# A change to a kernel

A Trainium2 kernel in raw Bass. Each change is traced through the code before it is run; then its result is given, and at the end why.

## The inputs

From the reference program:

~~~python
kernel_name = 'mk_adaln_ffn_d2_seqx_r8_3f1e5d'
~~~

The reference program's inputs, by name, type and shape:

~~~text
x: float32 [64, 32, 512]
itok_B_78_3631: int32 [64]
itok_B_2_6: int32 [64]
L0_cond_log_dt: float32 [32]
L0_cond_C: float32 [32, 64, 2]
L0_cond_log_A_real: float32 [32, 64]
L0_cond_A_imag: float32 [32, 64]
L0_cond_D: float32 [32]
L0_ffn_w1: float32 [1792, 512]
L0_ffn_w1_scale: float32 [14, 4]
L0_ffn_w3: float32 [1792, 512]
L0_ffn_w3_scale: float32 [14, 4]
L0_ffn_w2: float32 [512, 1792]
L0_ffn_w2_scale: float32 [4, 14]
L1_cond_W_gate: float32 [1376, 512]
L1_cond_W_up: float32 [1376, 512]
L1_cond_W_down: float32 [512, 1376]
L1_cond_A_gate: float32 [1, 16, 16, 512]
L1_cond_B_gate: float32 [1, 16, 1376, 16]
L1_cond_A_up: float32 [1, 16, 16, 512]
L1_cond_B_up: float32 [1, 16, 1376, 16]
L1_cond_A_down: float32 [1, 16, 16, 1376]
L1_cond_B_down: float32 [1, 16, 512, 16]
L1_ffn_W: float32 [512, 512]
L1_ffn_b: float32 [512]
~~~

## The kernel

This version passes the check below. Parts that the changes do not touch are left out, as marked.

~~~python
from contextlib import ExitStack
import numpy as np
import concourse.bass as bass
from concourse import mybir
F32 = mybir.dt.float32
F32R = mybir.dt.float32r
BF16 = mybir.dt.bfloat16
I32 = mybir.dt.int32
ALU = mybir.AluOpType
ACT = mybir.ActivationFunctionType
AX = mybir.AxisListType
P = 128
BATCH, HEADS, L = 64, 32, 512
TOK = BATCH * HEADS
KB = L // P
NT = 4
TT = TOK // NT
HPT = HEADS // NT
# ... lines 19 to 27 left out
GT = GB * HEADS
NSTATE = 64
NA, NB = 16, 32
KROW = L + P
YD, GD = 3, 4
ON_VECTOR = (3, 7, 11, 13, 15)
MAGIC = float(3 << 22)
LN2_HI, LN2_LO = 0.693359375, -2.12194440e-4
# ... lines 36 to 41 stand in the diff
    shape[dim] = n
    return ap.to_broadcast(shape)
def build(nc, x_t, par, d_row, length, idx, w0, sc0, w1, tab_a, tab_l, tab_bd, wq, bias, rowbase, out):
    with ExitStack() as top:
        scope = [top]
        def sb(name, shape, dt=F32):
            return scope[0].enter_context(nc.sbuf_tensor(name, shape, dt))
        def sem(name):
            return top.enter_context(nc.semaphore(name))
        krev = [nc.dram_tensor(n, (HEADS, KROW), F32, kind="Internal").ap() for n in ("krev_hi", "krev_lo")]
        ps_gu = [top.enter_context(nc.psum_tensor(f"ps_gu{i}", [P, 512], F32))[:] for i in range(3)]
        ps_d = top.enter_context(nc.psum_tensor("ps_d", [P, 4, 512], F32))
        ps_t = top.enter_context(nc.psum_tensor("ps_t", [P, 512], F32))
# ... lines 55 to 67 left out
        a_hi = sb("a_hi", [P, KB, TOK], F32R)
        a_lo = sb("a_lo", [P, KB, TOK], F32R)
        gu_hi = sb("gu_hi", [P, 2, 2, KB, P], F32R)
# ... lines 71 to 75 left out
        dn_hi = sb("dn_hi", [P, 2, L], F32R)
        dn_lo = sb("dn_lo", [P, 2, L], F32R)
        raw = sb("raw", [P, 2, 3, L])
        with ExitStack() as state_space:
            scope[0] = state_space
            par_sb = sb("par_sb", [P, 4, HEADS])
            e3 = sb("e3", [P, 3, HEADS])
            sm = [sb(f"sm{i}", [P, HEADS]) for i in range(8)]
            nri = sb("nri", [P, 2, HEADS])
# ... lines 85 to 91 stand in the diff
        scope[0] = top
        s_act = sb("s_act", [P, 2, TT])
        h_hi = sb("h_hi", [P, 2, TT], F32R)
        h_lo = sb("h_lo", [P, 2, TT], F32R)
# ... lines 96 to 107 left out
        s_chain = sem("s_chain")
# ... lines 109 to 111 left out
            if not (isinstance(n, int) and n == 0):
                eng.wait_ge(s, n)
        def mm3(pe, out_ap, st_hi, st_lo, mv_hi, mv_lo, start, stop, skip=False):
            pe.matmul(out_ap, st_hi, mv_hi, start=start, stop=False, skip_group_check=skip)
# ... lines 116 to 121 stand in the diff
        s_sc0, s_xh, s_xl = sem("s_sc0"), sem("s_xh"), sem("s_xl")
        s_grid, s_sin, s_theta, s_trig, s_sf, s_kp, s_kh, s_kl, s_kz = (sem(n) for n in (
            "s_grid", "s_sin", "s_theta", "s_trig", "s_sf", "s_kp", "s_kh", "s_kl", "s_kz"))
        s_kw = [sem(f"s_kw{t}") for t in range(NT)]
        s_step, s_pw, s_mag, s_plink, s_den = (sem(n) for n in ("s_step", "s_pw", "s_mag", "s_plink", "s_den"))
        s_raw0, s_wsc, s_whg, s_wlg, s_whd, s_wld = ([sem(f"{n}{f}") for f in range(2)] for n in (
            "s_raw0_", "s_wsc", "s_whg", "s_wlg", "s_whd", "s_wld"))
        s_conv, s_cmul, s_yhi, s_ylo = sem("s_conv"), sem("s_cmul"), sem("s_yhi"), sem("s_ylo")
        s_g, s_u, s_silu, s_mul, s_hh, s_hl, s_d = ([sem(f"{n}{f}") for f in range(2)] for n in (
            "s_g", "s_u", "s_silu", "s_mul", "s_hh", "s_hl", "s_d"))
        s_ev, s_evk, s_x1h, s_x1l = sem("s_ev"), sem("s_evk"), sem("s_x1h"), sem("s_x1l")
        s_wall, s_wsum, v_zero = sem("s_wall"), sem("s_wsum"), sem("v_zero")
        c_a, c_tr, c_ah, c_al, c_tp, c_tm, c_th, c_tl = ([sem(f"{n}{i}") for i in range(2)] for n in (
            "c_a", "c_tr", "c_ah", "c_al", "c_tp", "c_tm", "c_th", "c_tl"))
        r_l, r_lt, r_turn = sem("r_l"), sem("r_lt"), sem("r_turn")
        r_bh, r_bl, r_bl0, r_adh, r_adl = sem("r_bh"), sem("r_bl"), sem("r_bl0"), sem("r_adh"), sem("r_adl")
        r_tdm, r_tdh, r_tdl = sem("r_tdm"), sem("r_tdh"), sem("r_tdl")
        r_bd, r_bdh, r_bdl, q_bd = sem("r_bd"), sem("r_bdh"), sem("r_bdl"), sem("q_bd")
        q_td, q_tev = sem("q_td"), sem("q_tev")
        e_b, e_cc, e_qm, e_wp, e_wm, e_wq, e_ss, e_am, e_rt, e_cl, e_qb, e_tp, e_qt = (sem(n) for n in (
            "e_b", "e_cc", "e_qm", "e_wp", "e_wm", "e_wq", "e_ss", "e_am", "e_rt", "e_cl", "e_qb", "e_tp", "e_qt"))
        e_w = [sem(f"e_w{i}") for i in range(2)]
        e_zf, e_xs, e_xt, e_y, e_yb, e_gb, e_op, e_od, e_out = (sem(n) for n in (
            "e_zf", "e_xs", "e_xt", "e_y", "e_yb", "e_gb", "e_op", "e_od", "e_out"))
        ss, am, ra, cc, dq = (sb(n, [P, NSUB]) for n in ("ss", "am", "ra", "cc", "dq"))
        with ExitStack() as layer0:
            scope[0] = layer0
            scale0 = sb("scale0", [P, NF0, 12])
            cmask = sb("cmask", [P, KB, BATCH])
            toep_hi = sb("toep_hi", [P, HPT, L], F32R)
            toep_lo = sb("toep_lo", [P, HPT, L], F32R)
            with ExitStack() as lengths:
                scope[0] = lengths
                len_i = sb("len_i", [P, BATCH], I32)
                len_f = sb("len_f", [P, BATCH])
                pos = sb("pos", [P, KB, BATCH])
# ... lines 158 to 163 stand in the diff
            pow2 = sb("pow2", [P, 9])
            lgrid = sb("lgrid", [P, 64])
            shift = sb("shift", [P, 64])
            dm = sb("dm", [1, 2, HPT, NB])
            onehot = sb("onehot", [1, NA])
            zero = sb("zero", [HEADS, P])
            k_hi = sb("k_hi", [NA, 2, HPT, NB], F32R)
            k_lo = sb("k_lo", [NA, 2, HPT, NB], F32R)
            with ExitStack() as tables:
                scope[0] = tables
                theta = sb("theta", [P, HPT, 64])
                trig = sb("trig", [P, 2, HPT, 64])
# ... lines 176 to 184 left out
        pk = ps_d[0:NA, :, 0:HPT * NB].rearrange("a t (h b) -> a t h b", b=NB)
        a_hi4, a_lo4, acc4 = by_head(a_hi), by_head(a_lo), by_head(acc)
        x1b4 = x1b[:].rearrange("p k (b h) -> p k h b", h=HEADS)
        conv_bank = (ps_t[:], ps_gu[2])
# ... lines 189 to 240 left out
            return lr_raw[:, :, f * 2 * P:(f + 1) * 2 * P]
        def gather(pool, dst, table, group):
            return pool.indirect_dma_start(out=dst, out_offset=None, in_=table,
                                           in_offset=bass.IndirectOffsetOnAxis(ap=group, axis=0))
# ... lines 245 to 253 stand in the diff
                sp.dma_start(scale0[:].rearrange("p f c -> p (f c)"),
                             bass.AP(tensor=sc0.tensor, offset=0, ap=[[0, P], [1, NF0 * 12]])).then_inc(s_sc0, 16)
                for f in range(2):
                    sp.dma_start(raw[:, f].rearrange("p a n -> p (a n)"), w0[f]).then_inc(s_raw0[f], 16)
                sp.wait_ge(s_grid, 1)
                for i in range(2):
                    sp.dma_start(krev[i][:, L:KROW], zero[:]).then_inc(s_kz, 16)
# ... lines 261 to 280 stand in the diff
                for t in range(2, NT):
                    sp.dma_start(x_tile(acc, t), x_tile(x_t, t)).then_inc(s_x[t], 16)
                def weights(c):
                    for f in range(2):
                        sp.wait_ge(s_wlg[f], c)
                        sp.wait_ge(s_wld[f], c)
                        sp.dma_start(raw[:, f].rearrange("p a n -> p (a n)"),
                                     w0[bass.ds(c * 2 + f, 1)].rearrange("a p n -> p (a n)")).then_inc(s_raw0[f], 16)
                weights(1)
                sp.dma_start(rowb[:], rowbase).then_inc(s_rb, 16)
                with nc.allow_non_contiguous_dma(reason="512 small integers"):
                    for b in range(GB):
                        sp.dma_start(ixr[b * RANK:(b + 1) * RANK, :],
                                     bass.AP(tensor=idx.tensor, offset=b, ap=[[0, RANK], [GB, NG]])).then_inc(s_ix, 16)
# ... lines 295 to 297 left out
                sp.wait_ge(s_sf, 3 * NT)
# ... lines 299 to 301 left out
                for f in range(2):
                    sp.wait_ge(s_wlg[f], NC0)
                    sp.wait_ge(s_wld[f], NC0)
                    sp.dma_start(raw[:, f].rearrange("p a n -> p (a n)"), w1[f]).then_inc(s_raw0[f], 16)
                with sp.Fori(NC0, CL) as c:
                    for f in range(2):
                        sp.wait_ge(s_wlg[f], c + 1)
                        sp.wait_ge(s_wld[f], c + 1)
                        sp.dma_start(raw[:, f].rearrange("p a n -> p (a n)"),
                                     w1[bass.ds(c * 2 + (2 + f - 2 * NC0), 1)].rearrange("a p n -> p (a n)")).then_inc(s_raw0[f], 16)
# ... lines 312 to 319 left out
                sp.dma_start(bias_sb, bass.AP(tensor=bias.tensor, offset=0, ap=[[0, P], [1, L]])).then_inc(e_b, 16)
# ... lines 321 to 325 left out
            def _(pool):
# ... lines 327 to 330 left out
                pool.memset(shift[:], 0.0).then_inc(s_plink, 1)
                for k in range(9):
                    pool.memset(pow2[:, k:k + 1], float(1 << k))
                pool.memset(zero[:], 0.0).then_inc(s_grid, 1)
                pool.memset(dm[:], 0.0)
                pool.memset(onehot[:], 0.0).then_inc(s_grid, 1)
                pool_chain[0] += 1
                pool.wait_ge(s_plink, pool_chain[0])
                pool.memset(shift[:, 0:NA], 0.25)
                pool.memset(shift[0:64, 2 * NA:64], 0.25).then_inc(s_plink, 1)
                pool_chain[0] += 1
                pool.iota(pos[:], [[P, KB], [0, BATCH]], base=P - 1, channel_multiplier=-1,
                          allow_small_or_imprecise_dtypes=True).then_inc(s_grid, 1)
                def link(ins):
# ... lines 345 to 368 stand in the diff
                    if t >= 2:
                        pool.wait_ge(s_sf, 3 * (t - 1))
                    pool.memset(mg[:, :, NA - 1:NA], 1.0)
                    link(pool.memset(mg[:, :, NA + NB - 1:NA + NB], 1.0))
                    for e, first, doublings in ((NA + NB, 0, 5), (NA, 5, 4)):
                        for k in range(doublings):
                            n = 1 << k
# ... lines 376 to 392 stand in the diff
                lm = lmask[:].rearrange("p (b h) -> p b h", h=HEADS)
                pool.affine_select(out=lm, in_=lm, compare_op=ALU.is_ge, fill=0.0, base=0,
                                   pattern=[[-RANK, GB], [0, HEADS]], channel_multiplier=1).then_inc(s_grid, 1)
                pool.wait_ge(s_grid, 5)
                pool.affine_select(out=lm, in_=lm, compare_op=ALU.is_ge, fill=0.0, base=RANK - 1,
                                   pattern=[[RANK, GB], [0, HEADS]], channel_multiplier=-1).then_inc(s_grid, 1)
# ... lines 399 to 406 left out
                pool.tensor_scalar(ixr[:], ixr[:], float(RANK), 0.0, ALU.mult, ALU.add).then_inc(r_row, 1)
                pool.wait_ge(r_row, 1)
                pool.tensor_tensor(rows0[:], ixr[:], rowb[:], ALU.add).then_inc(r_row, 1)
                pool.tensor_tensor(rows[:], ixr[:], rowb[:], ALU.add).then_inc(r_row, 1)
# ... lines 411 to 448 left out
                def x_sums(first, end):
                    for s in range(first, end):
# ... lines 451 to 455 left out
                        pool.tensor_tensor(x_sum[s % 3].rearrange("p (k n) -> p k n", k=KB), a_hi[:, :, sl].bitcast(F32),
                                           a_lo[:, :, sl].bitcast(F32), ALU.add).then_inc(e_xs, 1)
# ... lines 458 to 468 left out
                for s in range(NSUB):
# ... lines 470 to 473 left out
                    pool.tensor_tensor(z[:, s], z[:, s], gb[:, s % GD], ALU.add).then_inc(e_op, 1)
            @block.tensor
            def _(pe):
                def state_sums(t):
                    pe.wait_ge(s_sf, 3 * (t + 1))
                    pe.matmul(pk[:, t], onehot[:], dm[:, t % 2], start=True, stop=True)
                    for h in range(HPT):
# ... lines 481 to 491 stand in the diff
                        if q == 1 and t:
                            pe.wait_ge(s_silu[1], t)
                        for i in range(2):
                            hh = 2 * q + i
                            for d in range(KB):
                                lags = slice(L - P * (d + 1), L - P * d)
                                h = t * HPT + hh
                                last = mm3(pe, bank[:, i, d:KB, :], toep_hi[:, hh, lags], toep_lo[:, hh, lags],
                                           a_hi4[:, 0:KB - d, h, :], a_lo4[:, 0:KB - d, h, :],
                                           start=(d == 0), stop=True, skip=True)
                        last.then_inc(s_conv, 1)
                def chunk(c, first, last_chunk):
                    for t in range(NT):
                        m = c * NT + t
                        if first:
                            pe.wait_ge(s_ylo, 4 * (t + 1))
                        for f in range(2):
# ... lines 509 to 518 left out
                                pe.wait_ge(s_silu[0], m + 1)
                            elif not (first and t == 0):
                                pe.wait_ge(s_mul[0], m)
                            for k in range(KB):
                                mv = (a_hi[:, k, t * TT:(t + 1) * TT], a_lo[:, k, t * TT:(t + 1) * TT])
# ... lines 524 to 536 stand in the diff
                            if t == 0:
                                pe.wait_ge(s_wld[f], c + 1)
                            pe.wait_ge(s_hl[f], m + 1)
                            if f == 0 and not (first and t == 0):
                                pe.wait_ge(s_ev, m)
                            for k in range(KB):
                                last = mm3(pe, ps_d[:, k], dn_hi[:, f, k * P:(k + 1) * P], dn_lo[:, f, k * P:(k + 1) * P],
                                           h_hi[:, f], h_lo[:, f], start=(f == 0), stop=(f == 1), skip=True)
                            last.then_inc(s_d[f], 1)
                def first_group(u):
# ... lines 547 to 551 left out
                        pe.wait_ge(s_silu[1], M1)
                    for j in range(2 * KB):
                        last = pe.transpose(first_bank[u][j // KB][:, (j % KB) * P:(j % KB + 1) * P],
                                            ar_raw[:, u, j * P:(j + 1) * P], ident_f[:])
# ... lines 556 to 562 stand in the diff
                    chunk(c, False, False)
                chunk(NC0 - 1, False, True)
                def transposes(u, n):
                    pe.wait_ge(c_a[u], n * 16 + 16)
# ... lines 567 to 570 left out
                def pair(i, last_pair):
                    for u in range(2):
                        first = isinstance(i, int) and i == 0
# ... lines 574 to 735 left out
                x_rows(3)
                products(3, 7)
                quantised(3)
                products(7, NSUB)
# ... lines 740 to 747 stand in the diff
                        act.wait_ge(s_sf, 3 * (t - 1))
                    act.activation(trig[:, t % 2], theta[:], ACT.Sin, scale=TWO_PI).then_inc(s_trig, 1)
                def x_high(t):
                    act.wait_ge(s_x[t], 16)
# ... lines 752 to 781 stand in the diff
                        for f in range(2):
                            act.wait_ge(s_g[f], m + 1)
                            if not (first and t == 0):
                                act.wait_ge(s_hl[f], m)
                            act.activation(s_act[:, f], ps_gu[G_BANK[f]], ACT.Silu).then_inc(s_silu[f], 1)
                            act.wait_ge(s_mul[f], m + 1)
                            if not (first and t == 0):
                                act.wait_ge(s_d[f], m)
                            act.activation(h_hi[:, f], s_act[:, f], ACT.Copy).then_inc(s_hh[f], 1)
                            if t == NT - 1:
                                if last_chunk:
                                    act.wait_ge(s_raw0[f], 16 * (NC0 + 1))
                                else:
                                    act.wait_ge(s_wsc[f], c + 2)
                                act.wait_ge(s_u[f], m + 1)
# ... lines 797 to 805 stand in the diff
                        if last_chunk and t == NT - 1:
                            for u in range(2):
                                act.wait_ge(c_tr[u], 1)
                                for w in range(2):
                                    ins = act.activation(ar_hi[:, u, w * KB:(w + 1) * KB].rearrange("p k n -> p (k n)"),
                                                         first_bank[u][w], ACT.Copy)
                                ins.then_inc(c_ah[u], 1)
                        if t == NT - 1:
                            for f in range(2):
                                act.wait_ge(s_d[f], m + 1)
                                act.activation(dn_hi[:, f], raw[:, f, 2], ACT.Copy).then_inc(s_whd[f], 1)
# ... lines 817 to 820 left out
                def x1_high(g):
                    act.activation(x_group(a_hi, g), x_group(x1b, g), ACT.Copy).then_inc(s_x1h, 1)
# ... lines 823 to 826 left out
                def split(u, n):
                    act.wait_ge(c_tr[u], n + 1)
                    past(act, c_tp[u], n)
                    act.activation(ar_hi[:, u].rearrange("p k n -> p (k n)"), a_bank[u], ACT.Copy).then_inc(c_ah[u], 1)
                def pair(i, last_pair):
                    for u in range(2):
                        first = isinstance(i, int) and i == 0
# ... lines 834 to 836 left out
                        act.activation(t_hi[:, :, bass.ds(i * (2 * GT) + u * GT, GT)],
                                       tm[:, u].rearrange("p (a n) -> p a n", a=2), ACT.Copy).then_inc(c_th[u], 1)
                        if not last_pair:
                            at = bass.ds(i * (2 * GT) + (2 + u) * GT, GT)
                            act.activation(a_hi[:, :, at], x1b[:, :, at], ACT.Copy).then_inc(s_x1h, 1)
# ... lines 842 to 978 left out
            def _(dve):
                def link(ins):
                    chain[0] += 1
                    ins.then_inc(s_chain, 1)
                    dve.wait_ge(s_chain, chain[0])
                def ts(o, i, a, b, op0, op1=None):
                    link(dve.tensor_scalar(o, i, a, b, op0, op1) if op1 is not None
                         else dve.tensor_scalar(o, i, a, None, op0))
                def tt(o, i, j, op):
                    link(dve.tensor_tensor(o, i, j, op))
                def stt(o, i, s, j, op0, op1):
                    link(dve.scalar_tensor_tensor(out=o, in0=i, scalar=s, in1=j, op0=op0, op1=op1))
                def exp32(o, i, n):
                    xc, k, r, p = (t[:, 0:n] for t in tmp)
                    ki = kint[:, 0:n]
                    ts(xc, i, -87.0, 88.0, ALU.max, ALU.min)
                    ts(k, xc, LOG2E, MAGIC, ALU.mult, ALU.add)
                    ts(k, k, MAGIC, None, ALU.subtract)
                    stt(r, k, -LN2_HI, xc, ALU.mult, ALU.add)
                    stt(r, k, -LN2_LO, r, ALU.mult, ALU.add)
                    ts(p, r, 1.0 / 5040, None, ALU.mult)
                    for c in (1.0 / 720, 1.0 / 120, 1.0 / 24, 1.0 / 6, 0.5, 1.0):
# ... lines 1001 to 1017 stand in the diff
                scale_1 = kint[:, 0:HEADS].bitcast(F32)
                tt(t0, tmp[3][:, 0:HEADS], scale_1, ALU.mult)
                stt(em, scale_1, -1.0, t0, ALU.add, ALU.add)
                dve.wait_ge(s_den, 1)
                link(dve.reciprocal(den, den))
                dve.wait_ge(s_sin, 2)
                sn, sh = trig_small[0], trig_small[1]
# ... lines 1025 to 1038 left out
                def state_tables(t):
                    hs = slice(t * HPT, (t + 1) * HPT)
                    tg, mg, st, fm = trig[:, t % 2], mag[:, t % 2], S[:, t % 2], Fm[:, t % 2]
                    dve.wait_ge(s_trig, t + 1)
                    if t >= 2:
                        dve.wait_ge(s_kp, t - 1)
                    tt(st, bc(c1[:, hs], 2, NA), tg[:, :, 0:NA], ALU.mult)
                    tt(S2[:], bc(c2[:, hs], 2, NA), tg[:, :, NA:2 * NA], ALU.mult)
                    tt(st, st, S2[:], ALU.add)
                    dve.wait_ge(s_mag, t + 1)
                    dve.tensor_tensor(st, st, mg[:, :, 0:NA], ALU.mult).then_inc(s_sf, 1)
# ... lines 1050 to 1058 stand in the diff
                    dve.tensor_tensor(x_tile(a_lo, t), x_tile(acc, t), x_tile(a_hi, t).bitcast(F32), ALU.subtract).then_inc(s_xl, 1)
# ... lines 1060 to 1084 stand in the diff
                    j = 4 * t + q
                    h0 = t * HPT + 2 * q
                    dve.wait_ge(s_yhi, j + 1)
# ... lines 1088 to 1105 stand in the diff
                    dve.tensor_tensor(x_group(a_lo, g), x_group(x1b, g), x_group(a_hi, g).bitcast(F32),
                                      ALU.subtract).then_inc(s_x1l, 1)
                def chunk(c, first, last_chunk):
                    for t in range(NT):
                        m = c * NT + t
                        for f in range(2):
                            dve.wait_ge(s_u[f], m + 1)
                            dve.wait_ge(s_silu[f], m + 1)
                            dve.tensor_tensor(s_act[:, f], s_act[:, f], ps_gu[U_BANK[f]], ALU.mult).then_inc(s_mul[f], 1)
                            dve.wait_ge(s_hh[f], m + 1)
                            if not (first and t == 0):
                                dve.wait_ge(s_d[f], m)
                            dve.tensor_tensor(h_lo[:, f], s_act[:, f], h_hi[:, f].bitcast(F32), ALU.subtract).then_inc(s_hl[f], 1)
                            if t == NT - 1:
                                dve.wait_ge(s_whg[f], c + 2)
                                dve.tensor_tensor(gu_lo[:, f].rearrange("p a k n -> p (a k n)"),
# ... lines 1122 to 1130 stand in the diff
                            x_low(t + 2)
                        if t == 1 and not last_chunk:
                            for f in range(2):
                                dve.wait_ge(s_raw0[f], c * 16 + 32)
                                w = raw[:, f].rearrange("p a (k n) -> p (a k) n", n=P)
                                sc = scale0[:, bass.ds(c * 2 + (2 + f), 1)].rearrange("p a c -> p (a c)")
                                dve.tensor_tensor(w, w, bc(sc, 2, P), ALU.mult).then_inc(s_wsc[f], 1)
                        if last_chunk and t == NT - 1:
                            for u in range(2):
                                dve.wait_ge(c_ah[u], 1)
                                for w in range(2):
                                    sl = slice(w * KB, (w + 1) * KB)
                                    ins = dve.tensor_tensor(ar_lo[:, u, sl].rearrange("p k n -> p (k n)"), first_bank[u][w],
# ... lines 1144 to 1147 left out
                        hs = slice(t * HPT, (t + 1) * HPT)
                        if last_chunk and t == NT - 1:
                            for b, n in ((0, GB), (GB, GB), (2 * GB, BATCH - 2 * GB)):
                                sl = slice(b, b + n)
                                dve.tensor_tensor(x1b4[:, :, hs, sl], acc4[:, :, hs, sl], ps_heads[:, :, :, sl],
                                                  ALU.add).then_inc(s_evk if n == GB else s_ev, 1)
# ... lines 1154 to 1156 left out
                        elif last_chunk:
                            dve.tensor_tensor(x1b4[:, :, hs], acc4[:, :, hs], ps_heads, ALU.add).then_inc(s_ev, 1)
                        else:
                            dve.tensor_tensor(x_tile(acc, t), x_tile(acc, t), ps_d[:], ALU.add).then_inc(s_ev, 1)
                        if t == NT - 1:
                            for f in range(2):
# ... lines 1163 to 1170 stand in the diff
                dve.wait_ge(s_id, 2)
                dve.tensor_copy(ident_b[:], ident_f[:]).then_inc(s_id, 1)
                dve.wait_ge(s_wall, 16)
                dve.tensor_reduce(wsum[:], w_all[:], AX.X, ALU.add, apply_absolute_value=True).then_inc(s_wsum, 1)
# ... lines 1175 to 1177 left out
                def split(u, n):
                    dve.wait_ge(c_ah[u], n + 1)
                    dve.tensor_tensor(ar_lo[:, u].rearrange("p k n -> p (k n)"), a_bank[u],
                                      ar_hi[:, u].rearrange("p k n -> p (k n)").bitcast(F32), ALU.subtract).then_inc(c_al[u], 1)
                def pair(i, last_pair):
                    for u in range(2):
                        first = isinstance(i, int) and i == 0
# ... lines 1185 to 1188 left out
                        dve.tensor_tensor(tm[:, u].rearrange("p (a n) -> p a n", a=2), t_bank[u],
                                          bc(lmask[:], 1, 2), ALU.mult).then_inc(c_tm[u], 1)
                        dve.wait_ge(c_th[u], i + 1)
                        at = bass.ds(i * (2 * GT) + u * GT, GT)
                        dve.tensor_tensor(t_lo[:, :, at], tm[:, u].rearrange("p (a n) -> p a n", a=2),
                                          t_hi[:, :, at].bitcast(F32), ALU.subtract).then_inc(c_tl[u], 1)
                        if not last_pair:
                            ahead = bass.ds(i * (2 * GT) + (2 + u) * GT, GT)
                            dve.wait_ge(s_x1h, 2 * i + (u + 3))
                            dve.tensor_tensor(a_lo[:, :, ahead], x1b[:, :, ahead], a_hi[:, :, ahead].bitcast(F32),
                                              ALU.subtract).then_inc(s_x1l, 1)
# ... lines 1200 to 1203 left out
                def link(ins):
                    chain[0] += 1
                    ins.then_inc(s_chain, 1)
                    dve.wait_ge(s_chain, chain[0])
# ... lines 1208 to 1220 left out
                def td_add(t, r):
                    dve.wait_ge(q_td, r + 2)
                    ts = td[:, t * TT:(t + 1) * TT]
                    dve.tensor_tensor(ts, ts, ps_t[:], ALU.add).then_inc(q_tev, 1)
                def b_split(n):
                    for f in range(2):
                        dve.wait_ge(r_bh, n + f + 1)
                        ins = dve.tensor_tensor(b_lo[:, f], b_rows(f), b_hi[:, f].bitcast(F32), ALU.subtract)
# ... lines 1229 to 1410 left out
~~~

## The check

Each version is built for the chip and then run in the instruction-level simulator with its race detector on. The run must end, and the outputs must be finite and agree with the reference within bounds. A version can fail by a data race, a semaphore race, a deadlock, NaN or inf, wrong values, a read of memory that it has not written, or a refusal by the build. The simulator fills memory that was never written with NaN and refuses most reads of bytes that still belong to an earlier tile. The race detector takes semaphore waits and drains, with what follows from them, as order. Queue order serves between TensorE's matmuls and transposes, except in the row-tile case below; on another engine it does not order a compute instruction's write after an earlier compute instruction's read, whatever the distance. It also counts as data races, when nothing orders them, two engines on one PSUM bank and 32-partition quadrant, reads included; two matmuls from different row tiles of one tiling mode into one bank and quadrant; and two Pool instructions in which different Q7 cores both read or both write the same 16 partitions, the cores being counted from each operand's start partition. A wait on an engine's compute instruction covers its earlier compute instructions. Most reads of SBUF or PSUM bytes last written under another tensor's name are refused, padding included.

## Change 1, to the kernel above

~~~diff
--- before.py
+++ after.py
@@ -36,6 +36,7 @@
 LOG2E = 1.4426950408889634
 TWO_PI = 6.283185
 EPS = 1e-5
+BUSY = 14
 def bc(ap, dim, n):
     ap = ap.unsqueeze(dim)
     shape = list(ap.shape)
@@ -85,7 +86,6 @@
             wri = sb("wri", [P, 2, HEADS])
             prod = sb("prod", [P, 2, 2, HEADS])
             pin = sb("pin", [P, 9, HEADS])
-            pw = sb("pw", [P, 9, HEADS])
             tmp = [sb(f"tmp{i}", [P, 9 * HEADS]) for i in range(4)]
             kint = sb("kint", [P, 9 * HEADS], I32)
             trig_small = (sb("sin1", [P, HEADS])[:], sb("sin2", [P, HEADS])[:])
@@ -116,6 +116,7 @@
             pe.matmul(out_ap, st_hi, mv_lo, start=False, stop=False, skip_group_check=skip)
             return pe.matmul(out_ap, st_lo, mv_hi, start=False, stop=stop, skip_group_check=skip)
         s_par, s_drow, s_len, s_ix, s_rb, s_id = (sem(n) for n in ("s_par", "s_drow", "s_len", "s_ix", "s_rb", "s_id"))
+        s_par2, s_kf, s_th, s_tl = (sem(n) for n in ("s_par2", "s_kf", "s_th", "s_tl"))
         r_row, r_next = sem("r_row"), sem("r_next")
         s_x = [sem(f"s_x{t}") for t in range(NT)]
         s_T = [sem(f"s_T{q}") for q in range(4)]
@@ -158,6 +159,9 @@
             scope[0] = layer0
             ytmp = sb("ytmp", [P, 2, 2, KB * BATCH])
             coef = [sb(f"coef{i}", [P, HEADS]) for i in range(2)]
+            turns = sb("turns", [P, HEADS])
+            pw = sb("pw", [P, 9, HEADS])
+            k_f = sb("k_f", [NA, HPT, NB])
             drow = sb("drow", [1, HEADS])
             ixr = sb("ixr", [P, NG], I32)
             rowb = sb("rowb", [P, NG], I32)
@@ -245,9 +249,9 @@
         with nc.Block() as block:
             @block.sync
             def _(sp):
-                sp.dma_start(e3[:, 2], par[:, 2]).then_inc(s_par, 16)
                 sp.dma_start(par_sb[:, 0:2], par[:, 0:2]).then_inc(s_par, 16)
-                sp.dma_start(par_sb[:, 2:4], par[:, 3:5]).then_inc(s_par, 16)
+                sp.dma_start(e3[:, 2], par[:, 2]).then_inc(s_par2, 16)
+                sp.dma_start(par_sb[:, 2:4], par[:, 3:5]).then_inc(s_par2, 16)
                 sp.dma_start(x_tile(acc, 0), x_tile(x_t, 0)).then_inc(s_x[0], 16)
                 sp.dma_start(drow[:], d_row).then_inc(s_drow, 16)
                 sp.dma_start(len_i[:], bass.AP(tensor=length.tensor, offset=0, ap=[[0, P], [1, BATCH]])).then_inc(s_len, 16)
@@ -261,20 +265,26 @@
                 def kernel_rows(t):
                     hs = slice(t * HPT, (t + 1) * HPT)
                     for s_half, half, dst in ((s_kh, k_hi, krev[0]), (s_kl, k_lo, krev[1])):
-                        sp.wait_ge(s_half, t + 1)
+                        sp.wait_ge(s_half, t)
                         sp.dma_start(dst[hs, 0:L].rearrange("h (a b) -> a h b", b=NB), half[:, t % 2].bitcast(F32)).then_inc(s_kw[t], 16)
+                def first_toeplitz():
+                    sp.wait_ge(s_kf, 1)
+                    sp.dma_start(krev[0][0:HPT, 0:L].rearrange("h (a b) -> a h b", b=NB), k_f[:]).then_inc(s_kw[0], 16)
+                    sp.wait_ge(s_kw[0], 16)
+                    sp.wait_ge(s_kz, 32)
+                    for q in range(4):
+                        sp.dma_start(toep_lo[:, 2 * q:2 * q + 2].bitcast(F32),
+                                     bass.AP(tensor=krev[0].tensor, offset=2 * q * KROW,
+                                             ap=[[1, P], [KROW, 2], [1, L]])).then_inc(s_T[q], 16)
                 def toeplitz(t):
                     sp.wait_ge(s_kw[t], 32)
                     for q in range(4):
-                        if t:
-                            sp.wait_ge(s_conv, 4 * (t - 1) + q + 1)
+                        sp.wait_ge(s_conv, 4 * (t - 1) + q + 1)
                         for i, dst in enumerate((toep_hi, toep_lo)):
                             sp.dma_start(dst[:, 2 * q:2 * q + 2].bitcast(F32),
                                          bass.AP(tensor=krev[i].tensor, offset=(t * HPT + 2 * q) * KROW,
                                                  ap=[[1, P], [KROW, 2], [1, L]])).then_inc(s_T[q], 16)
-                kernel_rows(0)
-                sp.wait_ge(s_kz, 32)
-                toeplitz(0)
+                first_toeplitz()
                 sp.dma_start(x_tile(acc, 1), x_tile(x_t, 1)).then_inc(s_x[1], 16)
                 kernel_rows(1)
                 toeplitz(1)
@@ -345,24 +355,10 @@
                     pool_chain[0] += 1
                     ins.then_inc(s_plink, 1)
                     pool.wait_ge(s_plink, pool_chain[0])
-                def ts(o, i, a, b, op0, op1=None):
-                    link(pool.tensor_scalar(o, i, a, b, op0, op1) if op1 is not None
-                         else pool.tensor_scalar(o, i, a, 0.0, op0, ALU.add))
                 def tt(o, i, j, op):
                     link(pool.tensor_tensor(o, i, j, op))
                 dt, ea, ai_in = e3[:, 0], e3[:, 1], e3[:, 2]
-                r0, den, d2 = sm[3][:], sm[4][:], sm[5][:]
-                def angles(t):
-                    hs = slice(t * HPT, (t + 1) * HPT)
-                    if t:
-                        pool.wait_ge(s_trig, t)
-                    if t >= 2:
-                        pool.wait_ge(s_sf, 3 * (t - 1))
-                    rnd = trig[:, t % 2]
-                    tt(theta[:], bc(r0[:, hs], 2, 64), bc(lgrid[:], 1, HPT), ALU.mult)
-                    tt(theta[:], theta[:], bc(shift[:], 1, HPT), ALU.add)
-                    ts(rnd, theta[:], MAGIC, MAGIC, ALU.add, ALU.subtract)
-                    pool.tensor_tensor(theta[:], theta[:], rnd, ALU.subtract).then_inc(s_theta, 1)
+                den, d2 = sm[4][:], sm[5][:]
                 def magnitudes(t):
                     hs = slice(t * HPT, (t + 1) * HPT)
                     mg = mag[:, t % 2]
@@ -376,17 +372,12 @@
                             tt(mg[:, :, e - 2 * n:e - n], mg[:, :, e - n:e], bc(pw[:, first + k, hs], 2, n), ALU.mult)
                     pool.sem_inc(s_mag, 1)
                 pool.wait_ge(s_step, 1)
-                angles(0)
                 tt(den, ea, ea, ALU.mult)
                 tt(d2, ai_in, ai_in, ALU.mult)
                 tt(den, den, d2, ALU.add)
                 pool.tensor_scalar(den, den, 0.5, 0.0, ALU.mult, ALU.add).then_inc(s_den, 1)
-                angles(1)
                 pool.wait_ge(s_pw, 1)
-                magnitudes(0)
-                magnitudes(1)
-                for t in range(2, NT):
-                    angles(t)
+                for t in range(NT):
                     magnitudes(t)
                 pool.memset(lmask[:], 0.5).then_inc(s_grid, 1)
                 pool.wait_ge(s_grid, 4)
@@ -481,11 +472,23 @@
                         last = pe.matmul(pk[:, t, h, :], S[:, t % 2, h, :], Fm[:, t % 2, h, :], start=False, stop=True,
                                          skip_group_check=True)
                     last.then_inc(s_kp, 1)
+                def busy_array():
+                    pe.wait_ge(s_xh, 1)
+                    pe.wait_ge(s_kw[0], 16)
+                    for k in range(BUSY):
+                        pe.matmul(ps_gu[0], a_hi[:, k % KB, 0:P], a_hi[:, k % KB, 0:TT], start=True, stop=True)
                 def conv(t):
                     pe.wait_ge(s_xl, t + 1)
                     for q in range(4):
                         j = 4 * t + q
-                        pe.wait_ge(s_T[q], 32 * (t + 1))
+                        if t == 0 and q == 2:
+                            state_sums(1)
+                        if t == 1 and q >= 2:
+                            state_sums(q)
+                        if t:
+                            pe.wait_ge(s_T[q], 32 * t + 16)
+                        else:
+                            pe.wait_ge(s_tl, q + 1)
                         bank = conv_bank[q % 2].rearrange("p (i k b) -> p i k b", i=2, k=KB)
                         if j >= 2:
                             pe.wait_ge(s_cmul, j - 1)
@@ -524,13 +527,10 @@
                                 last = mm3(pe, ps_gu[U_BANK[f]], gu_hi[:, f, 1, k], gu_lo[:, f, 1, k], *mv,
                                            start=(k == 0), stop=(k == KB - 1))
                             last.then_inc(s_u[f], 1)
-                        if first and t == 0:
-                            for n in range(2, NT):
-                                state_sums(n)
                         if first and t + 1 < NT:
                             conv(t + 1)
                         if first and t == 0:
-                            pe.wait_ge(s_kl, NT)
+                            pe.wait_ge(s_kl, NT - 1)
                         for f in range(2):
                             if last_chunk and t == NT - 1:
                                 first_group(f)
@@ -556,7 +556,7 @@
                     last.then_inc(c_tr[u], 1)
                 pe.wait_ge(s_grid, 2)
                 state_sums(0)
-                state_sums(1)
+                busy_array()
                 conv(0)
                 chunk(0, True, False)
                 with pe.Fori(1, NC0 - 1) as c:
@@ -740,8 +740,8 @@
             @block.scalar
             def _(act):
                 act.wait_ge(s_step, 1)
-                act.activation(trig_small[0], sm[3][:], ACT.Sin, scale=TWO_PI).then_inc(s_sin, 1)
-                act.activation(trig_small[1], sm[3][:], ACT.Sin, scale=TWO_PI / 2).then_inc(s_sin, 1)
+                act.activation(trig_small[0], turns[:], ACT.Sin, scale=TWO_PI).then_inc(s_sin, 1)
+                act.activation(trig_small[1], turns[:], ACT.Sin, scale=TWO_PI / 2).then_inc(s_sin, 1)
                 def sines(t):
                     act.wait_ge(s_theta, t + 1)
                     if t >= 2:
@@ -752,30 +752,35 @@
                     act.activation(x_tile(a_hi, t), x_tile(acc, t), ACT.Copy).then_inc(s_xh, 1)
                 def kernel_high(t):
                     act.wait_ge(s_kp, t + 1)
-                    if t >= 2:
-                        act.wait_ge(s_kw[t - 2], 32)
+                    if t == 3:
+                        act.wait_ge(s_kw[1], 32)
                     act.activation(k_hi[:, t % 2], pk[:, t], ACT.Copy).then_inc(s_kh, 1)
+                def conv_high(t, pairs=(0, 1, 2, 3)):
+                    for q in pairs:
+                        h0 = t * HPT + 2 * q
+                        act.wait_ge(s_cmul, 4 * t + q + 1)
+                        act.activation(a_hi4[:, :, h0:h0 + 2].rearrange("p k h b -> p h k b"),
+                                       ytmp[:, q % 2].rearrange("p h (k b) -> p h k b", k=KB), ACT.Copy).then_inc(s_yhi, 1)
                 sines(0)
                 x_high(0)
                 sines(1)
-                kernel_high(0)
-                sines(2)
-                kernel_high(1)
-                sines(3)
+                act.wait_ge(s_kp, 1)
+                act.activation(k_f[:], pk[:, 0], ACT.Copy).then_inc(s_kf, 1)
                 for f in range(2):
                     act.wait_ge(s_wsc[f], 1)
                     act.activation(gu_hi[:, f].rearrange("p a k n -> p (a k n)"),
                                    raw[:, f, 0:2].rearrange("p a n -> p (a n)"), ACT.Copy).then_inc(s_whg[f], 1)
+                    for q in (2 * f, 2 * f + 1):
+                        act.wait_ge(s_T[q], 16)
+                        act.activation(toep_hi[:, 2 * q:2 * q + 2], toep_lo[:, 2 * q:2 * q + 2].bitcast(F32),
+                                       ACT.Copy).then_inc(s_th, 1)
                     act.activation(dn_hi[:, f], raw[:, f, 2], ACT.Copy).then_inc(s_whd[f], 1)
-                def conv_high(t):
-                    for q in range(4):
-                        h0 = t * HPT + 2 * q
-                        act.wait_ge(s_cmul, 4 * t + q + 1)
-                        act.activation(a_hi4[:, :, h0:h0 + 2].rearrange("p k h b -> p h k b"),
-                                       ytmp[:, q % 2].rearrange("p h (k b) -> p h k b", k=KB), ACT.Copy).then_inc(s_yhi, 1)
-                conv_high(0)
+                conv_high(0, (0,))
+                kernel_high(1)
+                conv_high(0, (1, 2, 3))
                 x_high(1)
-                act.wait_ge(s_mag, NT)
+                sines(2)
+                sines(3)
                 def chunk(c, first, last_chunk):
                     for t in range(NT):
                         m = c * NT + t
@@ -797,9 +802,12 @@
                                 act.activation(gu_hi[:, f].rearrange("p a k n -> p (a k n)"),
                                                raw[:, f, 0:2].rearrange("p a n -> p (a n)"), ACT.Copy).then_inc(s_whg[f], 1)
                         if first and t == 0:
+                            conv_high(1, (0,))
                             kernel_high(2)
+                            conv_high(1, (1,))
                             kernel_high(3)
-                        if first and t + 1 < NT:
+                            conv_high(1, (2, 3))
+                        elif first and t + 1 < NT:
                             conv_high(t + 1)
                         if first and t + 2 < NT:
                             x_high(t + 2)
@@ -1001,17 +1009,33 @@
                         stt(p, p, c, r, ALU.add, ALU.mult)
                     ts(ki, k, 127.0, float(1 << 23), ALU.add, ALU.mult)
                     stt(o, p, 1.0, ki.bitcast(F32), ALU.add, ALU.mult)
-                dve.wait_ge(s_par, 48)
+                dve.wait_ge(s_par, 16)
                 exp32(e3[:, 0:2].rearrange("p a h -> p (a h)"), par_sb[:, 0:2].rearrange("p a h -> p (a h)"), 2 * HEADS)
                 dt, ea, ai_in = e3[:, 0], e3[:, 1], e3[:, 2]
-                ar, ai, ut, r0, den, d2, em, t0 = (t[:] for t in sm)
+                ar, ai, ut, _, den, d2, em, t0 = (t[:] for t in sm)
+                r0 = turns[:]
                 c1, c2 = coef[0][:], coef[1][:]
+                dve.wait_ge(s_par2, 32)
                 tt(ai, ai_in, dt, ALU.mult)
                 ts(ut, ai, 0.15915494309189535, None, ALU.mult)
                 ts(r0, ut, MAGIC, MAGIC, ALU.add, ALU.subtract)
                 dve.tensor_tensor(r0, ut, r0, ALU.subtract).then_inc(s_step, 1)
+                def angles(t):
+                    hs = slice(t * HPT, (t + 1) * HPT)
+                    rnd = trig[:, t % 2]
+                    if t:
+                        dve.wait_ge(s_trig, t)
+                    if t >= 2:
+                        dve.wait_ge(s_sf, 3 * (t - 1))
+                    tt(theta[:], bc(r0[:, hs], 2, 64), bc(lgrid[:], 1, HPT), ALU.mult)
+                    tt(theta[:], theta[:], bc(shift[:], 1, HPT), ALU.add)
+                    ts(rnd, theta[:], MAGIC, MAGIC, ALU.add, ALU.subtract)
+                    dve.tensor_tensor(theta[:], theta[:], rnd, ALU.subtract).then_inc(s_theta, 1)
                 stt(ar, ea, -1.0, dt, ALU.mult, ALU.mult)
                 dve.wait_ge(s_grid, 1)
+                dve.wait_ge(s_plink, 2)
+                dve.wait_ge(s_step, 1)
+                angles(0)
                 tt(pin[:], bc(ar, 1, 9), bc(pow2[:], 2, HEADS), ALU.mult)
                 exp32(pw[:].rearrange("p a h -> p (a h)"), pin[:].rearrange("p a h -> p (a h)"), 9 * HEADS)
                 dve.sem_inc(s_pw, 1)
@@ -1050,9 +1074,9 @@
                     dve.tensor_copy(dm[:, t % 2, :, NB - 1], drow[:, hs]).then_inc(s_sf, 1)
                     dve.tensor_tensor(fm, tg[:, :, 2 * NA:64], mg[:, :, NA:NA + NB], ALU.mult).then_inc(s_sf, 1)
                 def kernel_low(t):
-                    dve.wait_ge(s_kh, t + 1)
-                    if t >= 2:
-                        dve.wait_ge(s_kw[t - 2], 32)
+                    dve.wait_ge(s_kh, t)
+                    if t == 3:
+                        dve.wait_ge(s_kw[1], 32)
                     dve.tensor_tensor(k_lo[:, t % 2], pk[:, t], k_hi[:, t % 2].bitcast(F32), ALU.subtract).then_inc(s_kl, 1)
                 def x_low(t):
                     dve.wait_ge(s_xh, t + 1)
@@ -1060,25 +1084,21 @@
                 dve.wait_ge(s_drow, 16)
                 dve.wait_ge(s_grid, 2)
                 link(dve.memset(onehot[:, NA - 1:NA], 1.0))
-                state_tables(0)
-                state_tables(1)
-                kernel_low(0)
-                x_low(0)
-                kernel_low(1)
-                dve.wait_ge(s_len, 16)
-                link(dve.tensor_copy(len_f[:], len_i[:]))
-                dve.wait_ge(s_grid, 3)
-                link(dve.tensor_tensor(cmask[:], pos[:], bc(len_f[:], 1, KB), ALU.is_lt))
-                dve.wait_ge(s_sc0, 16)
-                for f in range(2):
+                def first_scale(f):
                     dve.wait_ge(s_raw0[f], 16)
                     w = raw[:, f].rearrange("p a (k n) -> p (a k) n", n=P)
                     dve.tensor_tensor(w, w, bc(scale0[:, f], 2, P), ALU.mult).then_inc(s_wsc[f], 1)
-                def first_weights(f):
+                def first_toeplitz_low(q):
+                    dve.wait_ge(s_th, q + 1)
+                    pair = toep_lo[:, 2 * q:2 * q + 2]
+                    dve.tensor_tensor(pair, pair.bitcast(F32), toep_hi[:, 2 * q:2 * q + 2].bitcast(F32),
+                                      ALU.subtract).then_inc(s_tl, 1)
+                def first_gate_up_low(f):
                     dve.wait_ge(s_whg[f], 1)
                     dve.tensor_tensor(gu_lo[:, f].rearrange("p a k n -> p (a k n)"), raw[:, f, 0:2].rearrange("p a n -> p (a n)"),
                                       gu_hi[:, f].rearrange("p a k n -> p (a k n)").bitcast(F32),
                                       ALU.subtract).then_inc(s_wlg[f], 1)
+                def first_down_low(f):
                     dve.wait_ge(s_whd[f], 1)
                     dve.tensor_tensor(dn_lo[:, f], raw[:, f, 2], dn_hi[:, f].bitcast(F32), ALU.subtract).then_inc(s_wld[f], 1)
                 def low_half(t, q):
@@ -1088,18 +1108,21 @@
                     hv = a_hi4[:, :, h0:h0 + 2].rearrange("p k h b -> p h k b").bitcast(F32)
                     dve.tensor_tensor(a_lo4[:, :, h0:h0 + 2].rearrange("p k h b -> p h k b"),
                                       ytmp[:, q % 2].rearrange("p h (k b) -> p h k b", k=KB), hv, ALU.subtract).then_inc(s_ylo, 1)
+                def mask(t, q):
+                    j = 4 * t + q
+                    dve.wait_ge(s_conv, j + 1)
+                    if j >= 2:
+                        dve.wait_ge(s_yhi, j - 1)
+                        dve.wait_ge(s_ylo, j - 1)
+                    dve.tensor_tensor(ytmp[:, q % 2], conv_bank[q % 2].rearrange("p (i n) -> p i n", i=2),
+                                      bc(cmask[:].rearrange("p k b -> p (k b)"), 1, 2), ALU.mult).then_inc(s_cmul, 1)
                 def masked(t):
                     for q in range(4):
-                        dve.wait_ge(s_conv, 4 * t + q + 1)
-                        if 4 * t + q >= 2:
-                            dve.wait_ge(s_yhi, 4 * t + q - 1)
-                            dve.wait_ge(s_ylo, 4 * t + q - 1)
-                        dve.tensor_tensor(ytmp[:, q % 2], conv_bank[q % 2].rearrange("p (i n) -> p i n", i=2),
-                                          bc(cmask[:].rearrange("p k b -> p (k b)"), 1, 2), ALU.mult).then_inc(s_cmul, 1)
+                        mask(t, q)
                         if q:
                             low_half(t, q - 1)
-                        if t == 0 and q < 2:
-                            first_weights(q)
+                        if t == 1 and q in (1, 2):
+                            kernel_low(q + 1)
                     low_half(t, 3)
                 def x1_low(g):
                     dve.wait_ge(s_x1h, g + 1)
@@ -1122,9 +1145,6 @@
                                                   raw[:, f, 0:2].rearrange("p a n -> p (a n)"),
                                                   gu_hi[:, f].rearrange("p a k n -> p (a k n)").bitcast(F32),
                                                   ALU.subtract).then_inc(s_wlg[f], 1)
-                        if first and t == 0:
-                            kernel_low(2)
-                            kernel_low(3)
                         if first and t + 1 < NT:
                             masked(t + 1)
                         if first and t + 2 < NT:
@@ -1163,8 +1183,37 @@
                                 dve.wait_ge(s_whd[f], c + 2)
                                 dve.tensor_tensor(dn_lo[:, f], raw[:, f, 2], dn_hi[:, f].bitcast(F32),
                                                   ALU.subtract).then_inc(s_wld[f], 1)
-                masked(0)
+                state_tables(0)
+                x_low(0)
+                angles(1)
+                dve.wait_ge(s_len, 16)
+                link(dve.tensor_copy(len_f[:], len_i[:]))
+                dve.wait_ge(s_grid, 3)
+                link(dve.tensor_tensor(cmask[:], pos[:], bc(len_f[:], 1, KB), ALU.is_lt))
+                dve.wait_ge(s_sc0, 16)
+                first_scale(0)
+                first_toeplitz_low(0)
+                state_tables(1)
+                first_toeplitz_low(1)
+                first_scale(1)
+                first_gate_up_low(0)
+                mask(0, 0)
+                first_toeplitz_low(2)
+                mask(0, 1)
+                first_toeplitz_low(3)
+                low_half(0, 0)
+                kernel_low(1)
+                first_gate_up_low(1)
+                mask(0, 2)
+                low_half(0, 1)
+                mask(0, 3)
+                low_half(0, 2)
+                low_half(0, 3)
+                for f in range(2):
+                    first_down_low(f)
+                angles(2)
                 x_low(1)
+                angles(3)
                 for n in range(2, NT):
                     state_tables(n)
                 chunk(0, True, False)
~~~

### Trace

1. Hunks in order.
- BUSY = 14.
- `pw` leaves `state_space`; sems s_par2, s_kf, s_th, s_tl are added.
- layer0 gains turns (128 B), pw (1152 B) and k_f (1024 B).
- SP parameter loads are split over s_par and s_par2.
- SP kernel_rows counts shift to `t`; first_toeplitz takes k_f through krev[0] into toep_lo.
- Pool loses `angles` and `ts`; magnitudes run 0..3 in a row.
- PE gains busy_array (ps_gu[0]); state_sums 1..3 move into conv; s_T, s_tl and s_kl counts change.
- ACT: turns, k_f, toep_hi, split conv_high, late sines, no s_mag wait.
- DVE: angles, toep_lo low half, reordered prologue, kernel_low inside masked.

2. Parameters. `s_par` gets one DMA, waited at 16. `s_par2` gets two, waited at 32, which is everything. Exp reads only par_sb[:, 0:2]. Pool reads `ai_in` after `s_step`, which DVE raises after its s_par2 wait. Closed.

3. Could another tensor reuse state_space bytes too early, now that `act.wait_ge(s_mag, NT)` is gone? The old scope holds 512+384+1024+256+256+512+1152+4608+1152+256 = 10112 B, or 11264 B with pw. s_act, h_hi and h_lo take 3 x 4096 = 12288 B and cover it. ACT writes s_act after s_g, hence after PE's s_ylo 4, hence after DVE finished the coefficients and its `s_den` wait. Pool's late reads of pw, and the late angle reads of r0, now touch layer0 tensors. Closed for these three. The later declarations at 96 to 107 are left out.

4. The `lengths` scope is 256+256+1024 = 1536 B, under ytmp's 4096 B, so turns, pw and k_f lie beyond it. ytmp is first written in mask(0, 0), after the linked cmask instruction. Layer0 growth is 2304 B; the full space total cannot be formed. What follows layer0 is left out too.

5. Does angles(0) read finished lgrid and shift? Pool increments s_plink at the zero memset, then at `pool.memset(shift[0:64, 2 * NA:64], 0.25)`. DVE waits `s_plink, 2`. The writer of lgrid lies in 327 to 330, left out; the two printed increments give 2 if the count starts at zero, and a wait covers earlier Pool instructions. Turns are covered by `dve.wait_ge(s_step, 1)`.

6. theta and trig. angles(1) waits s_trig 1, so ACT has read theta. angles(2) waits s_trig 2 and s_sf 3: state_tables(0) has finished reading slot 0. angles(3) waits s_trig 3 and s_sf 6 for slot 1. Linked instructions order the DVE writes and reads within each call. sines(2) and sines(3) wait s_theta 3 and 4. Magnitudes(2) and (3) reuse mag slots behind s_sf 3 and 6. Closed.

7. First Toeplitz. PE state_sums(0) waits s_sf 3 and raises s_kp 1. ACT copies pk[:, 0] to k_f, s_kf 1. SP writes krev[0] rows 0..7, waits s_kw[0] 16 and s_kz 32, then loads toep_lo. The largest row offset is 127+511 = 638, inside KROW 640. The dependent DMA waits for full completion, as the Trainium skill's DMA page requires. ACT waits s_T[q] 16, reads it as F32 and writes toep_hi; DVE waits s_th q+1 and subtracts in place, same bytes for input and output. PE waits s_tl q+1, which carries s_th with it. Closed.

8. Counts. s_T[q] is 16, then 48, 80, 112; PE waits 32t+16: 48, 80, 112. The second load to each pair follows s_conv q+1, so no other increment can meet the 16 wait, and both WAR cases close there. kernel_high(1), (2), (3) give s_kh 1, 2, 3; SP and kernel_low wait t. s_kl ends at 3 = NT-1. k_hi/k_lo slot 0 is first used at t = 2; slot 1 is reused at t = 3 behind `s_kw[1], 32`. s_kw[0] has a single 16, and the printed waits on it ask 16.

9. busy_array. Fourteen matmuls read a_hi tile 0 after s_xh 1, with 128 stationary columns and 512 moving. Output is one bank, ps_gu[0]; the convolution uses ps_t and ps_gu[2]. No engine reads ps_gu[0] before the gate/up results, and TensorE order covers its own later writes. ACT rewrites a_hi only after s_cmul 1, hence s_conv 1, whose increment covers the busy matmuls. The operand types are those already used in mm3.

10. Does the prologue deadlock?
- DVE: state_tables(0), x_low(0), angles(1), then first_scale(0), which ACT needs for gu_hi(0). ACT then gives s_th 1 and 2.
- DVE passes toeplitz_low(0), state_tables(1) (s_mag 2 needs no s_sf), toeplitz_low(1), first_scale(1). ACT can go on to s_th 3 and 4.
- PE conv q = 0 and 1 need s_tl 1 and 2, giving s_conv 1 and 2. At q = 2 state_sums(1) needs s_sf 6, already reached, then s_tl 3 and s_cmul 1.
- mask(0,0), toeplitz_low(2), mask(0,1) and toeplitz_low(3) supply these. low_half(0,0) needs s_yhi 1 from conv_high(0,(0,)). kernel_low(1) needs s_kh 1, from s_kp 2.
- mask(0,2) needs s_conv 3, s_yhi 1, s_ylo 1; mask(0,3) needs s_conv 4, yhi 2, ylo 2. All arrive.
- ACT next does x_high(1), sines(2), sines(3); DVE does first_down_low, angles(2), x_low(1), angles(3). Each wait finds its producer earlier in the other queue.

11. conv(1), the middle trip. q = 0 needs s_T[0] 48; SP has s_kh 1 and s_kl 1. q = 1 waits s_silu[1] 1, which DVE's multiplications let ACT reach. q = 2 runs state_sums(2) at s_sf 9. ACT's conv_high(1,(0,)) precedes kernel_high(2); DVE's low_half(1,0) precedes kernel_low(2): s_yhi 5, then s_kh 2. PE conv q = 2 needs s_cmul 5, already there. At q = 3, s_sf 12 gives s_kp 4, so kernel_high(3), kernel_low(3), mask(1,3) at s_conv 8. SP weights(1) needs s_wlg and s_wld 1, both raised before DVE's chunk. No cycle.

12. PSUM banks. pk[:, t] is bank t of ps_d, so PE writes bank 1, 2 or 3 while ACT or DVE reads another. kernel_low follows kernel_high through s_kh. The down product writes all four banks after s_kl 3, which covers ACT's reads as well. The convolution alternates banks behind s_cmul j-1. In ytmp, mask(j) waits s_yhi and s_ylo j-1. Closed.

13. S, Fm and dm: state_tables(2) and (3) wait s_kp 1 and 2, so PE has read the slot. The final trip waits s_conv 9..12 for toeplitz(3) and s_T 112; kernel work is finished by then. Pool's removed `ts` could be called in left-out lines; no printed Pool line calls it.

14. No fault is found on the printed lines. The riskiest new access is the in-place toep_lo subtraction between the DMA load and the next toeplitz load; `dve.wait_ge(s_th, q + 1)`, PE's `s_tl` wait and SP's s_conv wait close it. The remaining risk is the left-out allocation and s_plink lines. The forecast is a pass.

Verdict before the run: it passes the check (chance of passing: 82 in 100).

### Result

The version passed the check. It also gave the right result on a Trainium2 chip.

## Why change 1 passed

A near version deadlocked:

~~~text
DeadlockException: Deadlock detected!
simulate(): machine quiescent with 11 timeline(s) still parked — deadlock:
  Core 0: ACT waits for DVE, DVE waits for ACT.
  The program has branches, so an instruction said to be still to come may never run.
  Core 0: ACT is stuck at I-3577 (Activation, kernel.py:762): s_cmul (Sem155) is 2 and must be >= 3. DVE I-4466 (TensorTensor, kernel.py:1113) would add 1, but comes 3 instructions after I-4460, where DVE is stuck; 13 more instructions would add to it.
[cut]
~~~

From that version to this one:

~~~diff
--- before.py
+++ after.py
@@ -756,6 +756,6 @@
                         act.wait_ge(s_kw[1], 32)
                     act.activation(k_hi[:, t % 2], pk[:, t], ACT.Copy).then_inc(s_kh, 1)
-                def conv_high(t):
-                    for q in range(4):
+                def conv_high(t, pairs=(0, 1, 2, 3)):
+                    for q in pairs:
                         h0 = t * HPT + 2 * q
                         act.wait_ge(s_cmul, 4 * t + q + 1)
@@ -776,6 +776,7 @@
                                        ACT.Copy).then_inc(s_th, 1)
                     act.activation(dn_hi[:, f], raw[:, f, 2], ACT.Copy).then_inc(s_whd[f], 1)
-                conv_high(0)
+                conv_high(0, (0,))
                 kernel_high(1)
+                conv_high(0, (1, 2, 3))
                 x_high(1)
                 sines(2)
@@ -802,7 +803,10 @@
                                                raw[:, f, 0:2].rearrange("p a n -> p (a n)"), ACT.Copy).then_inc(s_whg[f], 1)
                         if first and t == 0:
+                            conv_high(1, (0,))
                             kernel_high(2)
+                            conv_high(1, (1,))
                             kernel_high(3)
-                        if first and t + 1 < NT:
+                            conv_high(1, (2, 3))
+                        elif first and t + 1 < NT:
                             conv_high(t + 1)
                         if first and t + 2 < NT:
@@ -1118,4 +1122,6 @@
                         if q:
                             low_half(t, q - 1)
+                        if t == 1 and q in (1, 2):
+                            kernel_low(q + 1)
                     low_half(t, 3)
                 def x1_low(g):
@@ -1140,7 +1146,4 @@
                                                   gu_hi[:, f].rearrange("p a k n -> p (a k n)").bitcast(F32),
                                                   ALU.subtract).then_inc(s_wlg[f], 1)
-                        if first and t == 0:
-                            kernel_low(2)
-                            kernel_low(3)
                         if first and t + 1 < NT:
                             masked(t + 1)
~~~

The order most easily broken is that of `kernel_high(1)` among the four `conv_high(0)` pairs. On the vector queue `kernel_low(1)` stands before `mask(0, 2)` and waits `s_kh` 1. In the near version all of `conv_high(0)` came first in ACT's queue: pair 2 waits `s_cmul` 3, which only `mask(0, 2)` raises, while `kernel_high(1)` stood behind it. The message shows ACT at `s_cmul` 2, needing 3, and DVE stuck at I-4460, ahead of I-4466; that I-4460 is `kernel_low(1)` is likely, since the message does not name its wait. Here `conv_high(0, (0,))` and then `kernel_high(1)` need only `s_cmul` 1 and `s_kp` 2. The latter comes from `state_sums(1)`, which PE issues before the third pair's own waits.

A second cycle stood in the near version (not run). DVE's `kernel_low(3)` before `masked(1)` needs `s_kh` 3, hence `s_kp` 4. PE issues `state_sums(3)` only at q = 3, after q = 2 has waited `s_cmul` 5, which `mask(1, 0)` raises. Moving `kernel_low(q + 1)` into `masked`, and `kernel_high(2)` and `kernel_high(3)` between the pairs, opens it. The rule, from the code and the message: each queue blocks at its first unmet wait.

The trace in hindsight. The forecast was right. Steps 10 and 11 decided it: they follow `s_kh` 1 and `s_yhi` 1 in the prologue, then `s_cmul` 5 and `s_kp` 4 in `conv(1)`, the orders that the near version broke. Step 14 names the in-place `toep_lo` subtraction as the riskiest access, while the near run points at the queue order. Steps 3, 4 and 5 left open the declarations and the start of Pool's chain; step 9 also rests on the left-out `x_tile` and `G_BANK`. The pass settles these doubts for the simulator, and the chip run gave the right result.

To carry over. When work is interleaved on several in-order queues, check for each moved wait that no instruction ahead of its producer needs something which stands behind that wait; do this for the prologue and for the first loop trip separately.
